# A change to a kernel

A Trainium2 kernel in Tile. Each change is traced through the code before it is run; then its result is given, and at the end why.

## The inputs

The reference program's inputs, by name, type and shape:

~~~text
x: float32 [1, 64, 64, 96]
L0_conv_in_proj_w: float32 [96, 384]
L0_conv_conv_w: float32 [192, 1, 3, 3]
L0_conv_conv_b: float32 [192]
L0_conv_x_proj_w: float32 [192, 38]
L0_conv_dt_proj_w: float32 [6, 192]
L0_conv_dt_proj_b: float32 [192]
L0_conv_A_log: float32 [192, 16]
L0_conv_D_skip: float32 [192]
L0_conv_out_proj_w: float32 [192, 96]
L0_conv_ln_g: float32 [192]
L0_conv_ln_b: float32 [192]
L1_conv_in_proj_w: float32 [384, 96]
L1_conv_conv_w: float32 [192, 1, 3, 3]
L1_conv_conv_b: float32 [192]
L1_conv_x_proj_weight: float32 [4, 38, 192]
L1_conv_dt_projs_weight: float32 [4, 192, 6]
L1_conv_dt_projs_bias: float32 [4, 192]
L1_conv_A_logs: float32 [4, 192, 16]
L1_conv_Ds: float32 [4, 192]
L1_conv_ln_gamma: float32 [192]
L1_conv_ln_beta: float32 [192]
L1_conv_out_proj_w: float32 [96, 192]
~~~

## The kernel

This version passes the check below. Parts that the changes do not touch are left out, as marked.

~~~python
from contextlib import ExitStack
import concourse.bass as bass
import concourse.tile as tile
from concourse import mybir
from concourse._compat import with_exitstack
from concourse.masks import make_identity
F32 = mybir.dt.float32
BF16 = mybir.dt.bfloat16
AF = mybir.ActivationFunctionType
ALU = mybir.AluOpType
AX = mybir.AxisListType
PSUM = bass.MemoryType.PSUM
DRAM = bass.MemoryType.DRAM
HW = 64
L = HW * HW
DM = 96
DI = 192
NS = 16
NP = NS // 2
RK = 6
TC = 1024
HT = TC // 2
NCH = L // TC
SR = HT // HW
NEAR = 3 * HW
FEWER = ((64, 1, 2), (32, 2, NP))
GONE = -106.0
NB = 96
NX = 2 * NB + 2 * RK
NC = NB + 2 * RK + NS
V_CW, V_CB, V_G, V_B, V_D = 0, 9, 10, 11, 12
NV = 16
HALF = (slice(0, 64), slice(64, 128))
# ... lines 34 to 46 left out
):
    nc = tc.nc
    const = ctx.enter_context(tc.tile_pool(name="const", bufs=1))
    pers = ctx.enter_context(tc.tile_pool(name="pers", bufs=1))
    wts = ctx.enter_context(tc.tile_pool(name="wts", bufs=1))
    swp = ctx.enter_context(tc.tile_pool(name="swp", bufs=1))
    dpool = ctx.enter_context(tc.tile_pool(name="dpool", bufs=1, space=DRAM))
    def table(name):
        tc.keep_in_program_order(nc.scalar.preload_act_table_set(name))
    def load_exp_ln():
        table("natural_log_exp_and_others")
    load_exp_ln()
    ident = const.tile([128, 128], F32, name="ident")
    make_identity(nc, ident)
    pos = const.tile([128, 128], F32, name="pos")
    nc.vector.memset(pos, 0.0)
    for half in HALF:
        nc.vector.memset(pos[half, half], 1.0 / DI)
    fold = const.tile([128, 128], F32, name="fold")
    for half in HALF:
        nc.vector.tensor_add(fold[:, half], ident[:, HALF[0]], ident[:, HALF[1]])
    fold2 = const.tile([128, 128], F32, name="fold2")
    nc.vector.tensor_scalar_mul(fold2, fold, 0.5)
    wide = []
    for h in range(2):
        t = const.tile([128, 128], F32, name=f"wide{h}")
        nc.vector.memset(t, 0.0)
        for half in HALF:
            nc.vector.tensor_copy(t[HALF[h], half], ident[HALF[h], HALF[h]])
        wide.append(t)
    one = const.tile([128, 1], F32, name="one")
    nc.vector.memset(one, 1.0)
    less1 = const.tile([128, 1], F32, name="less1")
    nc.vector.memset(less1, -1.0)
    lneps = const.tile([128, 1], F32, name="lneps")
    nc.vector.memset(lneps, 13.815510557964274)
    eps5 = const.tile([128, 1], F32, name="eps5")
    nc.vector.memset(eps5, 1e-5)
    gav = const.tile([DM, DM], F32, name="gav")
    nc.sync.dma_start(out=gav, in_=gavg)
    i3 = const.tile([NB, 32], F32, name="i3")
    nc.vector.tensor_add(i3, ident[0:NB, 0:32], ident[0:NB, 32:64])
    nc.vector.tensor_add(i3, i3, ident[0:NB, 64:96])
    selh = const.tile([NB, NS, 2, 64], BF16, name="selh")
# ... lines 91 to 97 left out
    def pick(d, m):
        return selh[:, NP * d + m].rearrange("p a b -> p (a b)")
    less = const.tile([NB, NB], BF16, name="less")
    nc.vector.tensor_scalar_mul(less, ident[0:NB, 0:NB], -1.0)
    u = [pers.tile([128, L // 2], F32, name=f"u{T}") for T in range(3)]
    y = [pers.tile([128, L // 2], F32, name=f"y{T}") for T in range(3)]
    xs = dpool.tile([DM, L], F32, name="xs")
    szd = [dpool.tile([3, 128, L // 2], F32, name=f"szd{l}") for l in range(2)]
    xp = ExitStack()
    xT = xp.enter_context(tc.tile_pool(name="xT0", bufs=1)).tile([DM, L], F32, name="xT0")
    with tc.tile_pool(name="ld", bufs=4) as ld, tc.tile_pool(
        name="ldp", bufs=4, space=PSUM
    ) as ldp:
        xr = x.rearrange("(g j p) c -> g p j c", p=128, j=4)
        for g in range(8):
            xt = ld.tile([128, 4, DM], F32, tag="xt", name=f"xt{g}")
            (nc.sync if g % 2 == 0 else nc.scalar).dma_start(out=xt, in_=xr[g])
            pt = ldp.tile([DM, 512], F32, tag="pt", name=f"pt{g}")
# ... lines 116 to 118 left out
    def columns(t, h, cols):
        return t.rearrange("p (c r w) -> p w c r", c=NCH, w=HW)[:, cols]
    def of_columns(t, h):
        return t.rearrange("p (w c h r) -> p w c h r", c=NCH, h=2, r=SR)[:, :, :, h, :]
    def along(d, t):
        return t[:, ::-1] if d else t
    def scan_weights(l):
        xw, dwb, am = [], [], []
        D = 1 + l
        for p in range(1 + l):
            lp = 2 * l + p
            w = swp.tile([128, 2, 3, NC], F32, tag=f"xw{p}", name=f"xw{lp}")
            v = swp.tile([128, 2, 3, 128], F32, tag=f"dwb{p}", name=f"dwb{lp}")
            e = swp.tile([128, 2, 3, NS + 1], F32, tag=f"ab{p}", name=f"ab{lp}")
            a = swp.tile([128, 2, 2, 3, NP], F32, tag=f"am{p}", name=f"am{lp}")
# ... lines 134 to 164 left out
    def decays(am):
        for a, e, D in am:
            for h, half in enumerate(HALF):
                tc.keep_in_program_order(
                    nc.scalar.activation(a[half, 0, 0:D], e[half, 0:D, :, h:NS:2], AF.Exp)
                )
            nc.vector.tensor_scalar_mul(a[:, 1, 0:D], a[:, 0, 0:D], -0.5)
            nc.vector.tensor_scalar_mul(a[:, 0, 0:D], a[:, 0, 0:D], -1.0)
        return [a for a, e, D in am]
    def row_of(rows, m, dst):
        for h, half in enumerate(HALF):
            q = 2 * m + h
            nc.sync.dma_start(
                out=dst[half], in_=rows[q : q + 1, :].to_broadcast(dst[half].shape)
            )
    def both(dst, src, queue=nc.sync):
        for half in HALF:
            for h in range(2):
                queue.dma_start(out=dst[half, ..., h, :], in_=src[HALF[h]])
    def near_scans(weights):
        xw, dwb = (v[0] for v in weights[:2])
        WN = 4 * NEAR
        with ExitStack() as sc:
            once = sc.enter_context(tc.tile_pool(name="near", bufs=1))
            nb = sc.enter_context(tc.tile_pool(name="nearb", bufs=2))
            pps = sc.enter_context(tc.tile_pool(name="nearp", bufs=1, space=PSUM))
            dram = sc.enter_context(tc.tile_pool(name="neard", bufs=1, space=DRAM))
            def parts(t):
                return t.rearrange("p (d w) -> p d w", w=NEAR)
            xd = once.tile([128, WN], F32, name="nxd")
            nc.gpsimd.memset(xd[96:128], 1.0)
            steady = once.tile([128, 6, NEAR], F32, name="steady")
            nc.gpsimd.memset(steady, 1.0)
            nc.gpsimd.memset(steady[:, :, 0:1], 0.0)
            us = once.tile([128, 3, 2, 2 * NEAR], F32, name="nus")
            k = NEAR // HW
            for T in range(3):
                ps = pps.tile([128, 2, 512], F32, tag=("y", "m")[T % 2], name=f"nu{T}")
# ... lines 203 to 220 left out
            ps = pps.tile([128, 2, 512], F32, tag="m", name="npj")[0:NC, :, 0 : 2 * NEAR]
# ... lines 222 to 231 left out
            C = []
            for w, m0, m1 in kinds:
                rows = dram.tile([NS, 4 * w], F32, name=f"nC{w}")
# ... lines 235 to 239 left out
            B3 = once.tile([NB, WN], BF16, name="nB3")
            left = once.tile([NB, WN], F32, name="nleft")
# ... lines 242 to 248 left out
            ps = pps.tile([128, 4, 512], F32, tag="B", name="npd")[:, 0:3, 0 : 2 * NEAR]
# ... lines 250 to 255 left out
            w, ln, t, v, dus, sums = (
                once.tile([128, 3, 2 * NEAR], F32, name=f"n{nm}")
                for nm in ("w", "ln", "t", "v", "dus", "sums")
            )
            dt, du, S = (
                once.tile([128, 3, 2, 2 * NEAR], F32, name=f"n{nm}") for nm in ("dt", "du", "S")
# ... lines 262 to 284 left out
            def four(t, T):
                return t[:, T].rearrange("p q (d w) -> p (q d) w", w=NEAR)
            top = once.tile([128, len(kinds), 3, 4], F32, name="top")
            most = once.tile([128, len(kinds) + 1, 3], F32, name="most")
            flag = once.tile([1, 1], mybir.dt.int32, name="flag")
            for i, (n, m0, m1) in enumerate(kinds):
                nc.vector.reduce_max(most[:, i, :], am[:, 0, 0, :, m0:m1], axis=AX.X)
            def reach():
# ... lines 293 to 301 left out
                ps = pps.tile([128, 2, 512], F32, tag="m", name="worst")
# ... lines 303 to 305 left out
            Bp = pps.tile([128, 4, 512], F32, tag="B", name="nB")
            Bf = Bp.rearrange("p a b -> p (a b)")
            B, cb, at = [], [], 0
            for n, m0, m1 in kinds:
                B.append([])
                t = once.tile([128, m1 - m0, 4 * n], F32, name=f"ncb{n}")
# ... lines 312 to 329 left out
            def operands(j):
                T, ks = units[j]
                long = sum(4 * kinds[i][0] * (kinds[i][2] - kinds[i][1]) for i in ks)
                a, b, wt, h, hc = live[j] = [
                    nb.tile([128, 1024], F32, tag=nm, name=f"n{nm}{j}")[:, 0:long]
# ... lines 335 to 337 left out
                for i in ks:
                    n, m0, m1 = kinds[i]
                    o0 = o
                    for m in range(m0, m1):
                        def state(t):
                            return t[:, o : o + 4 * n].rearrange("p (d w) -> p d w", w=n)
                        nc.scalar.activation(
# ... lines 345 to 360 left out
            def scan(j):
                T, ks = units[j]
                a, b, wt, h, hc = live[j]
                nc.vector.scalar_tensor_tensor(wt, wt, 1.0, b, ALU.add, ALU.mult)
                nc.vector.tensor_tensor_scan(h, a, wt, 0.0, ALU.mult, ALU.add)
                o = 0
                for i in ks:
                    n, m0, m1 = kinds[i]
                    s = slice(o, o + 4 * n * (m1 - m0))
                    nc.gpsimd.tensor_mul(hc[:, s], h[:, s], cb[i])
                    o = s.stop
            def add(j):
                T, ks = units[j]
                hc = live.pop(j)[4]
                if ks[0] == 0:
                    live["y"] = pps.tile([128, 2, 512], F32, tag="y", name=f"ny{T}")
                ps = live["y"][:, :, 0 : 2 * NEAR].rearrange("p q (d w) -> p q d w", w=NEAR)
                o = 0
                for i in ks:
                    n, m0, m1 = kinds[i]
                    for m in range(m0, m1):
                        for q in range(2):
                            nc.tensor.matmul(
                                ps[:, q, :, 0:n], fold2,
                                hc[:, o : o + 2 * n].rearrange("p (d w) -> p d w", w=n),
                                start=(m == 0), stop=(m == NP - 1),
                            )
                            o += 2 * n
                if ks[0]:
# ... lines 390 to 394 left out
                    ]
                    for h, half in enumerate(HALF):
                        nears.append(
                            (columns(yT[half], h, slice(0, k)), of_columns(ps[half, 1, 0], h))
# ... lines 399 to 405 left out
                    for to, of in nears:
                        nc.vector.tensor_add(to, of, to)
            for j in range(-1, len(units) + 1):
                for at, step in ((j + 1, operands), (j, scan), (j - 1, add)):
                    if 0 <= at < len(units):
                        step(at)
                if j == 1:
                    reach()
            return nc.values_load(
                flag, min_val=0, max_val=1,
                skip_runtime_bounds_check_because="a comparison gives 0 or 1",
            )
    GROUPS = [
        (p, d, c if d == 0 else NCH - 1 - c)
        for p in range(2) for d in (1 - p, p) for c in range(NCH)
    ]
    def far_scans(weights):
        xw, dwb, (am, *_) = (v[0] for v in weights)
        with ExitStack() as sc:
            pre = sc.enter_context(tc.tile_pool(name="fpre", bufs=1))
            mn = sc.enter_context(tc.tile_pool(name="fmn", bufs=2))
            pps = sc.enter_context(tc.tile_pool(name="fps", bufs=1, space=PSUM))
            dram = sc.enter_context(tc.tile_pool(name="fdram", bufs=2, space=DRAM))
            carry = pre.tile([128, 3, NP], F32, name="fcarry")
            sums = pre.tile([128, 3], F32, name="fsums")
            xd = pre.tile([128, TC], F32, name="fxd")
            nc.vector.memset(xd[96:128], 1.0)
            halves = [slice(0, HT), slice(HT, TC)]
            load_exp_ln()
            def chunk(k, p, d, c):
                first = c == (NCH - 1 if d else 0)
                cols = TC // HW
                us = []
                for T in range(3):
                    ps = pps.tile([128, TC], F32, tag="m", name=f"fu{k}_{T}")
                    for h in range(2):
                        if p == 0:
                            nc.tensor.matmul(
                                ps[:, halves[h]], wide[h], u[T][:, HT * c : HT * (c + 1)],
                                start=True, stop=True,
                            )
                            continue
                        for q, s in enumerate(halves):
                            w0 = cols * c + cols // 2 * q
                            nc.tensor.matmul(
# ... lines 451 to 453 left out
                    t = pre.tile([128, TC], F32, tag=f"us{T}", name=f"fus{k}_{T}")
                    nc.scalar.copy(t, ps)
                    us.append(t)
                ps = pps.tile([128, TC], F32, tag="m", name=f"fpj{k}")[0:NC]
                for s in halves:
                    for T in range(3):
                        nc.tensor.matmul(
                            ps[:, s], xw[0:64, 0, T, :], us[T][0:64, s],
                            start=(T == 0), stop=(T == 2),
                        )
                nc.scalar.copy(xd[0:NC], ps)
                C = dram.tile([NS, TC], F32, tag="C", name=f"fC{k}")
                nc.sync.dma_start(out=C, in_=xd[NC - NS : NC])
                B3 = pre.tile([NB, TC], BF16, tag="B3", name=f"fB3{k}")
                left = pre.tile([NB, TC], F32, tag="left", name=f"fleft{k}")
                nc.scalar.copy(B3, xd[0:NB])
                for r, of in ((32, xd), (64, xd), (64, left)):
                    q = slice(r, r + 32)
                    nc.gpsimd.tensor_sub(left[q], of[q], B3[q])
                    nc.gpsimd.tensor_copy(B3[q], left[q])
                for T in range(3):
                    ps = pps.tile([128, TC], F32, tag="m", name=f"fpd{k}_{T}")
                    for s in halves:
                        nc.tensor.matmul(
                            ps[:, s], dwb[96 : NC + 1, 0, T, :], xd[96 : NC + 1, s],
                            start=True, stop=True,
                        )
                    w, ln, t, dt, du, S = (
                        pre.tile([128, TC], F32, tag=nm, name=f"f{nm}{k}_{T}")
# ... lines 483 to 494 left out
                    nc.vector.tensor_tensor_scan(
                        along(d, S), one.to_broadcast([128, TC]), along(d, dt),
                        0.0 if first else sums[:, T : T + 1], ALU.mult, ALU.add,
                    )
                    nc.scalar.copy(sums[:, T : T + 1], along(d, S)[:, TC - 1 : TC])
                    yp = pps.tile([128, TC], F32, tag="y", name=f"fy{k}_{T}")
                    for m in range(NP):
                        cb, a, b, wt, h = (
                            mn.tile([128, TC], F32, tag=nm, name=f"f{nm}{k}_{T}_{m}")
# ... lines 504 to 506 left out
                        B = pps.tile([128, TC], F32, tag="B", name=f"fB{k}_{T}_{m}")
                        for s in halves:
                            nc.tensor.matmul(B[:, s], pick(0, m), B3[:, s], start=True, stop=True)
                        nc.scalar.activation(a, dt, AF.Exp, scale=am[:, 0, 0, T, m : m + 1])
# ... lines 511 to 515 left out
                        nc.vector.tensor_tensor_scan(
                            along(d, h), along(d, a), along(d, b),
                            0.0 if first else carry[:, T, m : m + 1], ALU.mult, ALU.add,
                        )
                        nc.scalar.copy(carry[:, T, m : m + 1], along(d, h)[:, TC - 1 : TC])
                        nc.gpsimd.tensor_mul(cb, h, cb)
                        for s in halves:
                            nc.tensor.matmul(
                                yp[:, s], fold2, cb[:, s], start=(m == 0), stop=(m == NP - 1)
                            )
                    for h, half in enumerate(HALF):
                        if p == 0:
                            to, of = y[T][half, HT * c : HT * (c + 1)], yp[half, halves[h]]
                        else:
                            to = columns(y[T][half], h, slice(cols * c, cols * (c + 1)))
                            of = of_columns(yp[half], h)
                        nc.vector.tensor_add(to, of, to)
            for k, (p, d, c) in enumerate(GROUPS):
                chunk(k, p, d, c)
    def scans(weights):
        xw, dwb, _ = weights
        pinned = []
        class Ordered:
            def __init__(self, engine):
                self.engine = engine
            def __getattr__(self, name):
                op = getattr(self.engine, name)
                def issue(*args, **more):
                    ins = op(*args, **more)
                    return tc.keep_in_program_order(ins) if pinned else ins
                return issue
        pe, act, dve, pool, sp = (
            Ordered(e) for e in (nc.tensor, nc.scalar, nc.vector, nc.gpsimd, nc.sync)
        )
        with ExitStack() as sc:
            pre = sc.enter_context(tc.tile_pool(name="pre", bufs=1))
            mn = sc.enter_context(tc.tile_pool(name="mn", bufs=3))
            pps = sc.enter_context(tc.tile_pool(name="pps", bufs=1, space=PSUM))
            dram = sc.enter_context(tc.tile_pool(name="dram", bufs=3, space=DRAM))
            load_exp_ln()
            am = decays(weights[2])
            carry = pre.tile([128, 3, NP], F32, name="carry")
            PER = 3 * NP
            LAG = 3
            halves = [slice(0, HT), slice(HT, TC)]
            state = [{} for _ in GROUPS]
            xd = pre.tile([128, TC], F32, name="xd")
            dve.memset(xd[96:128], 1.0)
            def spare(name, tag="v"):
                if tag[0] == "b":
                    return pps.tile([128, TC], F32, tag=tag, name=name)[:, 0:HT]
                return pps.tile([128, HT], F32, tag=tag, name=name)
            def views(t, c):
                k = SR // 2
                v = t.rearrange("p (r two w) -> p r two w", two=2, w=HW)[:, k * c : k * (c + 1)]
                def part(o):
                    return lambda s: s.rearrange("p (r two w) -> p r two w", two=2, w=HW)[:, :, o, :]
                return [(v[:, :, 0, :], part(0)), (v[:, :, 1, ::-1], part(1))]
            def chunk(t, c):
                return t[:, HT * c : HT * (c + 1)]
            def prelude(k):
                p, d, c = GROUPS[k]
                me = state[k]
                add_engine = pool if k else dve
                tags = ("y0", "y1", "y2", "b1", "v") if k == 0 else ("v",) * 5
                def turn(T):
                    t = pre.tile([128, HT // 2], F32, tag="turn", name=f"turn{k}_{T}")
                    v = views(u[T], c)[1][0]
                    t3 = t.rearrange("p (r w) -> p r w", w=HW)
                    act.copy(t3, v)
                    act.copy(v[:, :, ::-1], t3)
                def project(h):
                    ps = me["pj", h] = spare(f"pj{k}_{h}", tags[h])
                    for T in range(3):
                        pe.matmul(
                            ps[0:NC], xw[p][HALF[h], d, T, :], chunk(u[T], c)[HALF[h]],
                            start=(T == 0), stop=(T == 2),
                        )
                def projected(h):
                    act.copy(xd[0:NC, halves[h]], me["pj", h][0:NC])
                def first_part(h):
                    if h == 0:
                        me["B3"] = pre.tile([NB, TC], BF16, tag="B3", name=f"B3{k}", bufs=3)
                    act.copy(me["B3"][:, halves[h]], me["pj", h][0:NB])
                def less_part(h):
                    pe.matmul(
                        me["pj", h][0:NB], less, me["B3"][:, halves[h]],
                        start=False, stop=True, skip_group_check=True,
                    )
                def next_part(part, h):
                    q = slice(0, 64 - 32 * part)
                    act.copy(me["B3"][q, halves[h]], me["pj", h][q])
                def rows():
                    me["C"] = dram.tile([NS, TC], F32, tag="C", name=f"C{k}")
                    sp.dma_start(out=me["C"], in_=xd[NC - NS : NC])
                def tokens_B():
                    ps = me["ps"] = spare(f"tB{k}")
                    for q in range(8):
                        pe.transpose(
                            ps[:, 32 * q : 32 * (q + 1)],
                            xd[0:32, 128 * q : 128 * (q + 1)], ident[0:32, 0:32],
                        )
                def tokens_B_out():
                    t = me["BT"] = pre.tile([128, 8, NS], F32, tag="BT", name=f"BT{k}", bufs=2)
                    act.copy(
                        t,
                        me["ps"][:, 0:256]
                        .rearrange("p (q n) -> p q n", n=32)[:, :, NS * d : NS * (d + 1)],
                    )
                def tokens_du(e):
                    ps = me["ps"] = spare(f"tu{k}_{e}")
                    for T in range(3):
                        pe.transpose(
                            ps[:, 128 * T : 128 * (T + 1)],
                            me["su", T][:, 128 * e : 128 * (e + 1)], ident,
                        )
                def tokens_du_out(e):
                    t = me["duT", e] = pre.tile(
                        [128, 2, 3, 64], F32, tag=f"duT{e}", name=f"duT{k}_{e}"
                    )
                    act.copy(t, me["ps"][:, 0:384].rearrange("p (b h c) -> p h b c", h=2, c=64))
                def delta(T):
                    def begin():
                        ps = me["pd", T] = spare(f"pd{k}_{T}", tags[2 + T])
                        for h, half in enumerate(HALF):
                            pe.matmul(
                                ps[half], dwb[p][96 : NC + 1, d, T, half],
                                xd[96 : NC + 1, halves[h]], start=True, stop=True,
                            )
                    def new(nm, own):
                        t = me[nm, T] = pre.tile(
                            [128, HT], F32, tag=f"{nm}{T}" if own else nm, name=f"{nm}{k}_{T}"
                        )
                        return t
                    def absolute():
                        act.activation(new("su", True), me["pd", T], AF.Abs)
                    def positive():
                        act.activation(new("sp", True), me["pd", T], AF.Relu)
                    def exponent():
                        act.activation(new("w", False), me["su", T], AF.Exp, scale=-1.0)
                    def logarithm():
                        act.activation(new("ln", False), me["w", T], AF.Ln, bias=one)
                    def plus():
                        act.activation(me["pd", T], me["w", T], AF.Identity, bias=one)
                    def missed():
                        dve.scalar_tensor_tensor(
                            me["w", T], me.pop(("pd", T)), -1.0, me["w", T], ALU.add, ALU.subtract
                        )
                    def found():
                        add_engine.tensor_sub(me["ln", T], me["ln", T], me["w", T])
                    def whole():
                        add_engine.tensor_add(me["sp", T], me["sp", T], me["ln", T])
                    def times():
                        add_engine.tensor_mul(me["su", T], me["sp", T], chunk(u[T], c))
                    return [
                        begin, absolute, positive, exponent, logarithm, plus, missed,
                        found, whole, times,
                    ]
                def spread(T):
                    for nm, of in (("dt", "sp"), ("du", "su")):
                        t = me[nm, T] = pre.tile(
                            [128, TC], F32, tag=f"{nm}{T}", name=f"{nm}{k}_{T}"
                        )
                        both(t.rearrange("p (h t) -> p h t", h=2), me[of, T], sp)
                steps = []
                if (p, d) == (1, 0):
                    steps += [(-17 + T, lambda T=T: turn(T)) for T in range(3)]
                for h in range(2):
                    o = -13 + 3 * h
                    late = 0 if k else 9.5
                    steps += [
                        (o, lambda h=h: project(h)),
                        (o + 1, lambda h=h: projected(h)),
                        (o + 1 + late, lambda h=h: first_part(h)),
                        (o + 1 + late, lambda h=h: less_part(h)),
                        (o + 2 + late, lambda h=h: next_part(0, h)),
                        (o + 2 + late, lambda h=h: less_part(h)),
                        (o + 3 + late, lambda h=h: next_part(1, h)),
                    ]
                steps += [
                    (-9, rows), (-6.8, tokens_B), (-5.95, tokens_B_out),
                    *zip((-1.5, -1, -1, 0, 1, 1, 2, 3, 4, 5), delta(0)),
                    *zip((2.5, 3, 3, 4, 5, 5, 6, 7, 8, 9), delta(1)),
                    *zip((6.5, 7, 7, 8, 9, 9, 10, 11, 12, 13), delta(2)),
                ]
                steps += [(18.5 + e, lambda e=e: tokens_du(e)) for e in range(4)]
                steps += [(19 + e, lambda e=e: tokens_du_out(e)) for e in range(4)]
                steps += [(18 + 2 * T, lambda T=T: spread(T)) for T in range(3)]
                turns = (
                    (19, (4, 4, 4, 4)), (PER, (3, 1, 5, 1, 3, 3)), (PER + 6, (4, 2, 3, 1, 3, 3)),
                    (PER + 12, (2, 3, 3, 2, 3, 3)),
                )
                for i, (slot, counts) in enumerate(turns):
                    todo = [(e, h, n) for e in range(4) for h in range(2) for n in range(2)]
                    for s, count in enumerate(counts):
                        steps += [
                            (slot + s + 0.1, lambda i=i, at=at: product(k, i, *at))
                            for at in todo[:count]
                        ]
                        del todo[:count]
                return steps
            def product(k, i, e, h, n):
                me = state[k]
                if (h, n) == (0, 0):
                    me["bT", i, e] = mn.tile(
                        [128, 2, 3, 2, 64], F32, tag="bT", name=f"bT{k}_{i}{e}", bufs=7
                    )
                q = 2 * (2 * i + 1) + n
                act.mul(
                    me["bT", i, e][:, h, :, n, :], me["duT", e][:, h],
                    me["BT"][:, e + 4 * h, q : q + 1],
                )
            units = [
                (k, T, 2 * i + odd)
                for k in range(len(GROUPS)) for i in range(NP // 2) for T in range(3)
                for odd in range(2)
            ]
            N = len(units)
            live = {}
            def fetch_c(k, m):
                cb = state[k]["C", m] = mn.tile([128, TC], F32, tag="cb", name=f"cb{k}_{m}")
                for h, half in enumerate(HALF):
                    q = 2 * m + h
                    sp.dma_start(
                        out=cb[half], in_=state[k]["C"][q : q + 1, :].to_broadcast(cb[half].shape)
                    )
            def stage_B(j):
                k, T, m = units[j]
                ps = live["b", j] = pps.tile([128, TC], F32, tag="b0", name=f"b{j}")
                for s in halves:
                    pe.matmul(
                        ps[:, s], pick(GROUPS[k][1], m), state[k]["B3"][:, s], start=True, stop=True
                    )
            def stage_t(j):
                k, T, m = units[j]
                ps = live["b", j] = pps.tile([128, TC], F32, tag="b1", name=f"b{j}")
                for e in range(4):
                    t = state[k]["bT", m // 2, e]
                    for h in range(2):
                        q = e + 4 * h
                        pe.transpose(
                            ps[:, 128 * q : 128 * (q + 1)],
                            t[:, h, T].rearrange("p n c -> p (n c)"), ident,
                        )
            def stage_a(j):
                k, T, m = units[j]
                p, d, c = GROUPS[k]
                a = live["a", j] = mn.tile([128, TC], F32, tag="a", name=f"a{j}")
                act.activation(
                    a, state[k]["dt", T], AF.Exp, scale=am[p][:, 0, d, T, m : m + 1]
                )
            def stage_b(j):
                k, T, m = units[j]
                dve.tensor_mul(live["b", j], live["b", j], state[k]["du", T])
            def stage_s(j):
                k, T, m = units[j]
                p, d, c = GROUPS[k]
                h = live["h", j] = mn.tile([128, TC], F32, tag="h", name=f"h{j}")
                first = 0 if d == 0 else NCH - 1
                dve.tensor_tensor_scan(
                    along(d, h), along(d, live.pop(("a", j))), along(d, live.pop(("b", j))),
                    0.0 if c == first else carry[:, T, m : m + 1], ALU.mult, ALU.add,
                )
            def stage_k(j):
                k, T, m = units[j]
                p, d, c = GROUPS[k]
                if c != (NCH - 1 if d == 0 else 0):
                    act.copy(carry[:, T, m : m + 1], along(d, live["h", j])[:, TC - 1 : TC])
            def stage_c(j):
                k, T, m = units[j]
                hc = live["hc", j] = mn.tile([128, TC], F32, tag="hc", name=f"hc{j}", bufs=4)
                pool.tensor_mul(hc, live.pop(("h", j)), state[k]["C", m])
            def stage_r(j):
                k, T, m = units[j]
                p, d, c = GROUPS[k]
                v = live.pop(("hc", j))
                if m == 0:
                    ps = live["y", T] = pps.tile([128, HT], F32, tag=f"y{T}", name=f"ys{j}")
                    parts = [(chunk(y[T], c), lambda s: s)] if (p, d) != (1, 0) else views(y[T], c)
                    for q, (view, f) in enumerate(parts):
                        pe.matmul(f(ps), ident, view, start=(q == 0), stop=False)
                ps = live["y", T]
                for h, half in enumerate(HALF):
                    pe.matmul(
                        ps[half], fold[:, 0:64], v[:, halves[h]], start=False, stop=(m == NP - 1)
                    )
            def stage_y(j):
                k, T, m = units[j]
                p, d, c = GROUPS[k]
                if m == NP - 1:
                    ps = live.pop(("y", T))
                    parts = [(chunk(y[T], c), lambda s: s)] if (p, d) != (1, 1) else views(y[T], c)
                    for view, f in parts:
                        act.copy(view, f(ps))
            steps = [
                (PER * (k - 1) + slot, n, step, k)
                for k in range(len(GROUPS)) for n, (slot, step) in enumerate(prelude(k))
            ]
            steps.sort(key=lambda at: (at[0] >= 0, at[0] < 0 and at[3], at[:2]))
            while steps[0][0] < 0:
                steps.pop(0)[2]()
            def unit(step, at):
                if 0 <= at < N:
                    step(at)
            for j in range(-5, N + LAG + 2):
                if j == 0:
                    pinned.append(True)
                for ahead, odd in ((4, 0), (1, 1)):
                    k, i = divmod(j + ahead, PER)
                    if i % 6 == 0 and 0 <= k < len(GROUPS):
                        fetch_c(k, i // 3 + odd)
                unit(stage_B if j % 2 else stage_t, j + 1)
                unit(stage_a, j + 2)
                if j % 2 == 0:
                    unit(stage_b, j)
                unit(stage_r, j - LAG)
                unit(stage_s, j)
                unit(stage_k, j - 1)
                unit(stage_y, j - LAG - 1)
                unit(stage_c, j - 1)
                while steps and steps[0][0] < j + 1:
                    steps.pop(0)[2]()
    def start_y(mul, ds, T, s=slice(0, L // 2)):
        mul(y[T][:, s], u[T][:, s], ds[:, T : T + 1])
    def head(l, xT, w):
        ipw_s, v, ds = w["ipw"], w["v"], w["ds"]
        with ExitStack() as sc:
            cv = sc.enter_context(tc.tile_pool(name=f"cv{l}", bufs=1))
            cw = sc.enter_context(tc.tile_pool(name=f"cw{l}", bufs=3))
            cvp = sc.enter_context(tc.tile_pool(name=f"cvp{l}", bufs=2, space=PSUM))
            pad = [cv.tile([128, NCH, SR + 2, HW + 2], F32, name=f"pad{l}_{b}") for b in range(3)]
# ... lines 847 to 851 left out
            gst = cv.tile([DM, 6], F32, name=f"gst{l}")
            gm, rs = gst[:, 2:3], gst[:, 5:6]
            nc.vector.bn_aggr(gst[:, 0:2], w["st"].rearrange("p a b -> p (a b)"))
            pm = cvp.tile([DM, 1], F32, tag="z", name=f"pm{l}", bufs=3)
# ... lines 856 to 860 left out
            pv = cvp.tile([DM, 1], F32, tag="z", name=f"pv{l}", bufs=3)
# ... lines 862 to 864 left out
            xn = cv.tile([DM, L], F32, name=f"xn{l}")
# ... lines 866 to 869 left out
            def project(b, c):
                ps = cvp.tile([128, HT], F32, tag="in", name=f"in{l}_{b}_{c}", bufs=3)
                for h, half in enumerate(HALF):
                    g = 2 * c + h
                    nc.tensor.matmul(
                        ps[half], ipw_s[:, 64 * b : 64 * b + 64], xn[:, g * 512 : (g + 1) * 512],
                        start=True, stop=True,
                    )
                nc.scalar.copy(
                    pad[b][:, c, 1 : SR + 1, 1 : HW + 1], ps.rearrange("p (r w) -> p r w", w=HW)
                )
            def borders(b):
                ps = cvp.tile([128, 2, NCH, HW], F32, tag="ed", name=f"ed{l}_{b}")
                lhs = ipw_s[:, 64 * b : 64 * b + 64]
                for h, half in enumerate(HALF):
                    for below in range(2):
                        row = [SR * (2 * c + h + below) - 1 + below for c in range(NCH)]
# ... lines 887 to 891 left out
                        )
                        nc.scalar.copy(
                            pad[b][half, s, (SR + 1) * below, 1 : HW + 1], ps[half, below, s]
                        )
            def gate(b, c):
                ps = cvp.tile([128, HT], F32, tag="z", name=f"z{l}_{b}_{c}", bufs=3)
                for h, half in enumerate(HALF):
                    g = 2 * c + h
                    nc.tensor.matmul(
                        ps[half], ipw_s[:, DI + 64 * b : DI + 64 * b + 64],
                        xn[:, g * 512 : (g + 1) * 512], start=True, stop=True,
                    )
                sz = cw.tile([128, HT], F32, tag="sz", name=f"sz{l}_{b}_{c}")
                nc.scalar.activation(sz, ps, AF.Silu)
                nc.sync.dma_start(out=szd[l][b, :, HT * c : HT * (c + 1)], in_=sz)
            taps = [(i, j) for i in range(3) for j in range(3)]
            W2 = HW + 2
            def finish(b, cut, of):
                nc.scalar.activation(
                    u[b][:, cut].rearrange("p (c r w) -> p c r w", r=SR, w=HW), of, AF.Silu,
                    bias=v[:, b, V_CB : V_CB + 1],
                )
                start_y(nc.scalar.mul, ds, b, cut)
            def conv_by_products(b, c):
                ps = cvp.tile([128, HT], F32, tag="in", name=f"cp{l}_{b}_{c}", bufs=3)
                for k, (i, j) in enumerate(taps):
                    nc.tensor.matmul(
                        ps.rearrange("p (r w) -> p r w", w=HW), diag[:, k, :],
                        pad[b][:, c, i : i + SR, j : j + HW],
                        start=(k == 0), stop=(k == len(taps) - 1),
                    )
                finish(
                    b, slice(HT * c, HT * (c + 1)), ps.rearrange("p (c r w) -> p c r w", c=1, w=HW)
                )
            def conv(b, s):
                room = cw.tile([128, 2, SR, W2], F32, tag="acc", name=f"acc{l}_{b}_{s}")
                acc = room.rearrange("p c r w -> p c (r w)")[:, :, 0 : SR * W2 - 2]
                for k, (i, j) in enumerate(taps):
                    o = i * W2 + j
                    src = pad[b].rearrange("p c r w -> p c (r w)")[
# ... lines 932 to 934 left out
                    if k == 0:
                        nc.vector.tensor_scalar_mul(acc, src, wk)
                    else:
                        nc.vector.scalar_tensor_tensor(acc, src, wk, acc, ALU.mult, ALU.add)
                finish(b, slice(1024 * s, 1024 * (s + 1)), room[:, :, :, 0:HW])
# ... lines 940 to 946 left out
            diag = cv.tile([128, len(taps), 128], F32, name=f"diag{l}")
            for k in range(len(taps)):
                nc.scalar.mul(diag[:, k, :], ident, v[:, 2, V_CW + k : V_CW + k + 1])
            conv(0, 0)
# ... lines 951 to 957 left out
    def tail(l, w, xT):
        op, v = w["op"], w["v"]
        with ExitStack() as sc:
            fin = sc.enter_context(tc.tile_pool(name=f"fin{l}", bufs=3))
            fps = sc.enter_context(tc.tile_pool(name=f"fps{l}", bufs=2, space=PSUM))
            order = range(NCH - 1, -1, -1)
            sz = {}
            for c in order:
                for T in range(3):
                    t = sz[c, T] = fin.tile(
# ... lines 968 to 971 left out
                nc.sync.dma_start(out=xT[:, cut], in_=xs[:, cut])
            live = {}
            def centre(c):
                cut = slice(HT * c, HT * (c + 1))
                pm = fps.tile([128, HT], F32, tag="m", name=f"m_{l}_{c}")
                for T in range(3):
                    nc.tensor.matmul(pm, pos, y[T][:, cut], start=(T == 0), stop=(T == 2))
                for T in range(3):
                    nc.vector.tensor_sub(y[T][:, cut], y[T][:, cut], pm)
                    sq = live[c, T] = fin.tile([128, HT], F32, tag=f"sq{T}", name=f"sq{l}_{c}_{T}")
                    nc.scalar.activation(sq, y[T][:, cut], AF.Square)
            def scale(c):
                cut = slice(HT * c, HT * (c + 1))
                pv = fps.tile([128, HT], F32, tag="v", name=f"v_{l}_{c}", bufs=1)
                for T in range(3):
                    nc.tensor.matmul(pv, pos, live[c, T], start=(T == 0), stop=(T == 2))
                rstd = fin.tile([128, HT], F32, tag="rstd", name=f"rstd{l}_{c}")
                if c == order[0]:
# ... lines 990 to 992 left out
                for T in range(3):
                    q = live[c, T] = fin.tile([128, HT], F32, tag=f"g{T}", name=f"g{l}_{c}_{T}")
# ... lines 995 to 1000 left out
            def project(c):
                gs = [live.pop((c, T)) for T in range(3)]
                po = fps.tile([DM, 2, HT], F32, tag="o", name=f"o{l}_{c}")
                for T in range(3):
                    for h, half in enumerate(HALF):
                        nc.tensor.matmul(
                            po[:, h], op[half, T, :], gs[T][half], start=(T == 0), stop=(T == 2)
                        )
                for h in range(2):
# ... lines 1010 to 1012 left out
                    if l == 0:
                        nc.vector.bn_stats(w["next"][:, g, :], xT[:, cut])
                        nc.sync.dma_start(out=xs[:, cut], in_=xT[:, cut])
            def tokens(c):
                for g in (2 * c, 2 * c + 1):
                    pt = fps.tile([128, 4, DM], F32, tag="t", name=f"t{l}_{g}", bufs=1)
                    for j in range(4):
                        t = slice(g * 512 + 128 * j, g * 512 + 128 * (j + 1))
                        nc.tensor.transpose(pt[:, j], xT[:, t], ident[0:DM, 0:DM])
                    ob = fin.tile([128, 4, DM], F32, tag="ob", name=f"ob{g}")
                    nc.scalar.copy(ob, pt)
                    nc.sync.dma_start(
                        out=out[g * 512 : (g + 1) * 512, :].rearrange("(j p) c -> p j c", p=128),
                        in_=ob,
                    )
            steps = (centre, scale, project) + ((tokens,) if l else ())
            for i in range(NCH + len(steps) - 1):
                for lag, step in enumerate(steps):
                    if 0 <= i - lag < NCH:
                        step(order[i - lag])
    st = [pers.tile([DM, 8, 6], F32, name=f"st{l}") for l in range(2)]
# ... lines 1034 to 1036 left out
    for l in range(2):
        w = {"st": st[l], "next": st[1]}
        ipw_s = w["ipw"] = wts.tile([DM, 2 * DI], F32, name=f"ipw{l}")
        nc.sync.dma_start(out=ipw_s, in_=ipw[l])
        v = w["v"] = wts.tile([128, 3, NV], F32, name=f"v{l}")
        op = w["op"] = wts.tile([128, 3, DM], F32, name=f"op{l}")
        for half in HALF:
            nc.sync.dma_start(out=v[half], in_=vec[l].rearrange("(b p) n -> p b n", b=3))
        for half in HALF:
            nc.sync.dma_start(out=op[half], in_=opw[l].rearrange("(b p) n -> p b n", b=3))
        ds = w["ds"] = wts.tile([128, 3], F32, name=f"ds{l}")
# ... lines 1048 to 1060 left out
        xT = xp.enter_context(tc.tile_pool(name=f"xT{l + 1}", bufs=1)).tile(
# ... lines 1062 to 1080 left out
    def direction(l, k):
        if l == 0:
            return c0("x_proj_w"), c0("dt_proj_w"), c0("A_log"), c0("dt_proj_b")
        return (
            c1("x_proj_weight")[k].T,
            c1("dt_projs_weight")[k].T,
            c1("A_logs").reshape(4, DI, NS)[k],
            c1("dt_projs_bias")[k],
        )
# ... lines 1090 to 1112 left out
def kernel(**inputs):
# ... lines 1114 to 1118 left out
    for name, v in _packed(inputs).items():
        v = np.ascontiguousarray(v)
        arrays[f"in_{name}_dram"] = v
        args.append(
            nc.dram_tensor(
# ... lines 1124 to 1126 left out
    args.append(nc.dram_tensor("out_0_dram", (L, DM), F32, kind="ExternalOutput").ap())
# ... lines 1128 to 1132 left out
~~~

## The check

Each version is built for the chip and then run in the instruction-level simulator with its race detector on. The run must end, and the outputs must be finite and agree with the reference within bounds. A version can fail by a data race, a semaphore race, a deadlock, NaN or inf, wrong values, a read of memory that it has not written, or a refusal by the build. The simulator fills memory that was never written with NaN and refuses most reads of bytes that still belong to an earlier tile. Tile gives a tile its slot at its first write; tiles of one tag take their slots in the order in which the code first writes them, while other ready work may be reordered; a deadlock over slots is found when the kernel is built.

## Change 1, to the kernel above

~~~diff
--- before.py
+++ after.py
@@ -556,6 +556,8 @@
             am = decays(weights[2])
             carry = pre.tile([128, 3, NP], F32, name="carry")
             PER = 3 * NP
+            ORDER = "RTTT" + 4 * "RTRTT"
+            by_rows, by_tokens = range(3), range(3, NP)
             LAG = 3
             halves = [slice(0, HT), slice(HT, TC)]
             state = [{} for _ in GROUPS]
@@ -693,17 +695,17 @@
                         (o + 3 + late, lambda h=h: next_part(1, h)),
                     ]
                 steps += [
-                    (-9, rows), (-6.8, tokens_B), (-5.95, tokens_B_out),
-                    *zip((-1.5, -1, -1, 0, 1, 1, 2, 3, 4, 5), delta(0)),
-                    *zip((2.5, 3, 3, 4, 5, 5, 6, 7, 8, 9), delta(1)),
-                    *zip((6.5, 7, 7, 8, 9, 9, 10, 11, 12, 13), delta(2)),
+                    (-9, rows), (-6.8, tokens_B), (-5.85, tokens_B_out),
+                    *zip((-1.5, -1, -1, 0, 1, 1, 2, 3, 4, 6), delta(0)),
+                    *zip((2.5, 3, 3, 4, 5, 5, 6, 8, 9, 11), delta(1)),
+                    *zip((6.5, 7, 7, 8, 9, 9, 10, 12, 14, 16), delta(2)),
                 ]
                 steps += [(18.5 + e, lambda e=e: tokens_du(e)) for e in range(4)]
                 steps += [(19 + e, lambda e=e: tokens_du_out(e)) for e in range(4)]
-                steps += [(18 + 2 * T, lambda T=T: spread(T)) for T in range(3)]
+                steps += [(slot, lambda T=T: spread(T)) for T, slot in enumerate((19.5, 21.2, 22.2))]
                 turns = (
-                    (19, (4, 4, 4, 4)), (PER, (3, 1, 5, 1, 3, 3)), (PER + 6, (4, 2, 3, 1, 3, 3)),
-                    (PER + 12, (2, 3, 3, 2, 3, 3)),
+                    (19, (4, 4, 4, 4)), (PER - 1, (2, 5, 2, 3, 4)), (PER + 4, (5, 2, 5, 2, 2)),
+                    (PER + 8, (1, 5, 2, 4, 2, 2)), (PER + 13, (1, 5, 2, 4, 2, 2)),
                 )
                 for i, (slot, counts) in enumerate(turns):
                     todo = [(e, h, n) for e in range(4) for h in range(2) for n in range(2)]
@@ -720,16 +722,17 @@
                     me["bT", i, e] = mn.tile(
                         [128, 2, 3, 2, 64], F32, tag="bT", name=f"bT{k}_{i}{e}", bufs=7
                     )
-                q = 2 * (2 * i + 1) + n
+                q = 2 * by_tokens[i] + n
                 act.mul(
                     me["bT", i, e][:, h, :, n, :], me["duT", e][:, h],
                     me["BT"][:, e + 4 * h, q : q + 1],
                 )
-            units = [
-                (k, T, 2 * i + odd)
-                for k in range(len(GROUPS)) for i in range(NP // 2) for T in range(3)
-                for odd in range(2)
-            ]
+            kinds = {"R": iter([(T, m) for m in by_rows for T in range(3)]),
+                     "T": iter([(T, m) for m in by_tokens for T in range(3)])}
+            group = [next(kinds[kind]) for kind in ORDER]
+            begins = {T: [t for t, m in group].index(T) for T in range(3)}
+            ends = {T: PER - 1 - [t for t, m in group[::-1]].index(T) for T in range(3)}
+            units = [(k, T, m) for k in range(len(GROUPS)) for T, m in group]
             N = len(units)
             live = {}
             def fetch_c(k, m):
@@ -741,16 +744,16 @@
                     )
             def stage_B(j):
                 k, T, m = units[j]
-                ps = live["b", j] = pps.tile([128, TC], F32, tag="b0", name=f"b{j}")
+                ps = live["b", j] = pps.tile([128, TC], F32, tag=f"b{j % 2}", name=f"b{j}")
                 for s in halves:
                     pe.matmul(
                         ps[:, s], pick(GROUPS[k][1], m), state[k]["B3"][:, s], start=True, stop=True
                     )
             def stage_t(j):
                 k, T, m = units[j]
-                ps = live["b", j] = pps.tile([128, TC], F32, tag="b1", name=f"b{j}")
+                ps = live["b", j] = pps.tile([128, TC], F32, tag=f"b{j % 2}", name=f"b{j}")
                 for e in range(4):
-                    t = state[k]["bT", m // 2, e]
+                    t = state[k]["bT", m - by_tokens[0], e]
                     for h in range(2):
                         q = e + 4 * h
                         pe.transpose(
@@ -780,7 +783,9 @@
                 k, T, m = units[j]
                 p, d, c = GROUPS[k]
                 if c != (NCH - 1 if d == 0 else 0):
-                    act.copy(carry[:, T, m : m + 1], along(d, live["h", j])[:, TC - 1 : TC])
+                    sp.dma_start(
+                        out=carry[:, T, m : m + 1], in_=along(d, live["h", j])[:, TC - 1 : TC]
+                    )
             def stage_c(j):
                 k, T, m = units[j]
                 hc = live["hc", j] = mn.tile([128, TC], F32, tag="hc", name=f"hc{j}", bufs=4)
@@ -789,7 +794,7 @@
                 k, T, m = units[j]
                 p, d, c = GROUPS[k]
                 v = live.pop(("hc", j))
-                if m == 0:
+                if j % PER == begins[T]:
                     ps = live["y", T] = pps.tile([128, HT], F32, tag=f"y{T}", name=f"ys{j}")
                     parts = [(chunk(y[T], c), lambda s: s)] if (p, d) != (1, 0) else views(y[T], c)
                     for q, (view, f) in enumerate(parts):
@@ -797,12 +802,12 @@
                 ps = live["y", T]
                 for h, half in enumerate(HALF):
                     pe.matmul(
-                        ps[half], fold[:, 0:64], v[:, halves[h]], start=False, stop=(m == NP - 1)
+                        ps[half], fold[:, 0:64], v[:, halves[h]], start=False, stop=(j % PER == ends[T])
                     )
             def stage_y(j):
                 k, T, m = units[j]
                 p, d, c = GROUPS[k]
-                if m == NP - 1:
+                if j % PER == ends[T]:
                     ps = live.pop(("y", T))
                     parts = [(chunk(y[T], c), lambda s: s)] if (p, d) != (1, 1) else views(y[T], c)
                     for view, f in parts:
@@ -817,22 +822,28 @@
             def unit(step, at):
                 if 0 <= at < N:
                     step(at)
+            def of_rows(j):
+                return ORDER[j % PER] == "R"
+            R, S = by_rows, by_tokens
+            fetches = {
+                20: [(5, S[0])], 23: [(1, R[0])], 1: [(0, S[1])], 5: [(0, S[2])], 8: [(0, R[1])],
+                10: [(0, S[3])], 15: [(0, R[2])], 16: [(0, S[4])],
+            }
             for j in range(-5, N + LAG + 2):
                 if j == 0:
                     pinned.append(True)
-                for ahead, odd in ((4, 0), (1, 1)):
-                    k, i = divmod(j + ahead, PER)
-                    if i % 6 == 0 and 0 <= k < len(GROUPS):
-                        fetch_c(k, i // 3 + odd)
-                unit(stage_B if j % 2 else stage_t, j + 1)
+                unit(stage_B if of_rows(j + 1) else stage_t, j + 1)
                 unit(stage_a, j + 2)
-                if j % 2 == 0:
+                if of_rows(j):
                     unit(stage_b, j)
                 unit(stage_r, j - LAG)
                 unit(stage_s, j)
                 unit(stage_k, j - 1)
                 unit(stage_y, j - LAG - 1)
                 unit(stage_c, j - 1)
+                for ahead, m in fetches.get(j % PER, ()):
+                    if 0 <= j + ahead < N:
+                        fetch_c((j + ahead) // PER, m)
                 while steps and steps[0][0] < j + 1:
                     steps.pop(0)[2]()
     def start_y(mul, ds, T, s=slice(0, L // 2)):
~~~

### Trace

**Step 1. The diff, hunk by hunk.**
- Constants: `ORDER`, `by_rows = range(3)`, `by_tokens = range(3, NP)`.
- Prelude: later slots for `tokens_B_out`, `found`, `whole`, `times` and `spread` (tags v, w, ln, su, sp, dt, du, BT). `turns` now has five entries (tag bT, bufs=7).
- `product`: column `q = 2 * by_tokens[i] + n` of BT.
- `units`: built from `ORDER`; `begins` and `ends` per T.
- `stage_B` and `stage_t`: PSUM tag `b{j % 2}`; key `m - by_tokens[0]`.
- `stage_k`: a copy on ACT becomes a DMA on SP, from h to carry.
- `stage_r` and `stage_y`: group start, stop and evacuation by `begins` and `ends` (tags y0 to y2).
- Loop: `fetches` table (tag cb, 3 slots); `stage_b` only for "R" units.

**Step 2. The units.** PER = 24. `ORDER` has 4 + 4·5 = 24 letters: R 1 + 8 = 9 = 3·3, and T 3 + 12 = 15 = 5·3. Neither iterator runs dry. By position, (T,m): 0 (0,0); 1-3 (0..2,3); 4 (1,0); 5 (0,4); 6 (2,0); 7, 8 (1,4),(2,4); 9 (0,1); 10 (0,5); 11 (1,1); 12, 13 (1,5),(2,5); 14 (2,1); 15 (0,6); 16 (0,2); 17, 18 (1,6),(2,6); 19 (1,2); 20 (0,7); 21 (2,2); 22, 23 (1,7),(2,7). Every pair occurs once. `begins` = 0, 2, 3; `ends` = 20, 22, 23.

**Step 3. Is a y bank opened or closed at the wrong unit?** T = 1 opens at unit 2 with m = 3, and (1,0) comes later with `start=False`; the identity matmul at the opening covers the bank. The stop falls on units 20, 22, 23. `stage_y` runs at iteration 24, 26, 27, and the next openings in `stage_r` at 27, 29, 30. The y tags never need two slots.

**Step 4. b tags.** At iteration j, unit j+1 takes the slot of unit j−1, whose last reader `stage_s(j-1)` was issued one iteration earlier. Units 1, 2, 3 are all T and alternate b1, b0, b1. For k = 0, `spare` uses b1 for `pd1`, and `missed` pops it before the loop. Banks: 2+2+3+1 = 8. An R unit gets `stage_b` before its scan; a T unit is already a product. The scan has one PSUM input.

**Step 5. Does bT with 7 slots stall?** Relative to the group, the tiles of i = 0 start at iterations −5, −4, −3, −2. i = 1 (2,5,2,3,4): −1, 0, 1, 3. i = 2 (5,2,5,2,2): 4, 4, 6, 7. i = 3: 8, 9, 11, 12. i = 4: 13, 14, 16, 17. All counts sum to 16. Last reads by `stage_t` fall at iterations 2, 7, 12, 17, 22.
Tile number n needs tile n−7 released. Tile 7 (iteration 3) needs tile 0 (2). Tile 11 (7) needs tile 4, last read at 7, and the steps are issued after the units. Tile 15 (12) needs tile 8 (12). Tile 19 (17) needs tile 12 (17). Tile 23 (22, next group) needs tile 16 (22). In program order all are free.
Completeness before first read: i = 1 done at 3, read at 4; i = 2 at 8, read at 9; i = 3 at 13, read at 14; i = 4 at 18, read at 19. Key i = m − 3 runs 0 to 4, and q reaches 15 < NS.

**Step 6. BT and duT.** The last `product` of group k is at 24(k−1) + 42.1 = 24k + 18.1. BT of k+2 is written at 24(k+1) − 5.85 = 24k + 18.15, so the two-slot tag is free just in time. The old −5.95 would have given 18.05. duT0 of k+1 is written at slot 43, after 42.1.

**Step 7. The single-slot tags w and ln.** `found` of delta(1) and `exponent` of delta(2) both have slot 8. `whole` of delta(1) and `logarithm` of delta(2) both have slot 9. The sort key `at[:2]` breaks the tie by list index, and delta(1) is listed first, so the reader comes before the new tile. delta(2) ends `whole` at 14 and `times` at 16, before `tokens_du` at 18.5. Tag v: `missed` of delta(2) at 10, next `project` at 11; `tokens_B_out` of k+1 at 18.15, `tokens_du` at 18.5; last out at 22, next `begin` at 22.5.

**Step 8. Does the late `times` meet `turn`?** `turn(1)` of k falls at slot 8 of k−1, before `times(1)` at 11. `turn` runs only for (1,0) and touches chunk c; k−1 has another chunk (k = 8: chunk 0 against 3; k = 9: 1 against 0). The bytes are disjoint.

**Step 9. dt, du, sp, su.** `spread` runs at iterations 19, 21, 22. The last `stage_a` of the old dt is at 18, 20, 21; the last `stage_b` of the old du at 16, 19, 21. The next group's `stage_a` for unit 24 is at 22, after spread(0). su and sp are rewritten at 23, after 22.2.

**Step 10. cb, 3 slots.** Fetches: m3 at −4, m0 at −1, m4 at 1, m5 at 5, m1 at 8, m6 at 10, m2 at 15, m7 at 16, then m3 at 20, m0 at 23, m4 at 25. Last `stage_c` reads: m3 4, m0 7, m4 9, m5 14, m1 15, m6 19, m2 22, m7 24. Each fetch comes one iteration after the release of the tile three earlier: 5/4, 8/7, 10/9, 15/14, 16/15, 20/19, 23/22, 25/24. First uses (m0 at 1, m3 at 2, m4 at 6, m1 at 10, m5 at 11, m6 at 16, m2 at 17, m7 at 21) all follow their fetches. First trip: j = −4 gives 20, k = (1)//24 = 0. Last: j = 380 gives 385 ≥ 384 and is skipped.

**Step 11. The carry DMA.** It is SBUF to SBUF, [128,1] to [128,1], fp32, legal on SP. `stage_k(j-1)` precedes `stage_c(j-1)`, which pops h, so the key is present. Could the next scan read a stale carry, or could h be overwritten? Both are Tile tiles, so the dependencies on h (3 slots) and on carry get waits. The scan 24 units later reads that column. The Trainium skill says a dependent access must wait for the DMA's full semaphore count, and Tile makes such waits. SP waits only for earlier instructions, so no cycle arises. For d = 1 the source has step −1 and count 1; the Trainium skill does not say that a one-element reversed pattern is refused.

**Step 12. Unseen lines.** The fill of `selh` (lines 91 to 97) is left out. `pick(1, 1)` is newly used here; `selh` has NS rows of entries. No space is added. hc: allocation at u+1, read at u+3, 4 slots suffice.

**Step 13. Weighing.** No fault was found. The riskiest new access is the carry DMA out of h with its reversed view, closed by Tile's tracking of both tiles. The tightest slots are bT and BT, closed by the step calls following the unit stages and by −5.85. The forecast is that the version should pass.

Verdict before the run: it passes the check (chance of passing: 86 in 100).

### Result

The version passed the check. It also gave the right result on a Trainium2 chip.

## Why change 1 passed

A near version deadlocked:

~~~text
DeadlockException: Deadlock detected!
Tile BT2_11279 (needed by I-11280, InstTensorCopy from kernel.py::544) is waiting for a slot of tag 'BT' of pool 'pre' (bufs=2); all of that tag's slots are held by BT0_10617, BT1_10787.
Tile tu1_0_11283 (needed by I-11284, InstMatmult from kernel.py::544) is waiting for a slot of tag 'v' of pool 'pps' (bufs=1); all of that tag's slots are held by tB2_11258.
If the tiles on a line above must be live at the same time, raise bufs= for their tag or give some of them another tag.
  line 1139, in kernel: with tile.TileContext(nc) as tc:
~~~

From that version to this one:

~~~diff
--- before.py
+++ after.py
@@ -696,5 +696,5 @@
                     ]
                 steps += [
-                    (-9, rows), (-6.8, tokens_B), (-5.95, tokens_B_out),
+                    (-9, rows), (-6.8, tokens_B), (-5.85, tokens_B_out),
                     *zip((-1.5, -1, -1, 0, 1, 1, 2, 3, 4, 6), delta(0)),
                     *zip((2.5, 3, 3, 4, 5, 5, 6, 8, 9, 11), delta(1)),
~~~

The tightest place is tag `BT`, `bufs=2`. Group k's last two `product` calls read `me["BT"]` at 24(k−1) + 37 + 5.1 = 24k + 18.1. `tokens_B_out` of group k+2 takes that slot at 24(k+1) − 5.85 = 24k + 18.15, so in the sorted step list the readers come first.

The near version had −5.95, which gives 24k + 18.05. For k = 0 the copy that first writes BT2 then stands before the two remaining `act.mul` reads of BT0. Both are ACT instructions held by `keep_in_program_order`, so the copy waits for a slot that only later ACT work frees.

The message fits: BT2 waits while BT0 and BT1 hold the tag. The one-slot `v` is held by tB2, whose reader is the blocked copy, so tu1_0, the `tokens_du` tile at 18.5, waits too. The message names the tiles; that the ACT order closes the cycle follows from the code. The only line that differs is the −5.85 slot. The near version has no program, so nothing of it reached a chip; this version was right in the simulator and on the chip.

The deciding rule, program order on a pinned engine against a full tag, comes from the code and the message.

The trace in hindsight. Step 6 decided it: it sets 24k + 18.1 against 24k + 18.15 and adds "The old −5.95 would have given 18.05", exactly the near version's order, though it does not spell out the cycle on ACT. The bT, `cb`, w, ln and y counts in steps 3, 5, 7 and 10 hold. Step 11's "so no cycle arises" was asserted rather than traced; the clean build settles it. The passing runs also settle the one-element reversed DMA source and step 12's doubt about `selh`, whose fill is left out.

To carry over. When a change retimes steps pinned to one engine, compare each new tile's first write with the last read of the tile whose slot it takes, down to the fraction of a slot and the sort order. Inside one iteration the order of the steps still decides between a pass and a deadlock at build.
